# A change to a kernel

A Trainium2 kernel in Tile for eight cores. Each change is traced through the code before it is run; then its result is given, and at the end why.

## The inputs

From the reference program:

~~~python
kernel_name = 'mk_adj_ffn_d1_adj_r2_e00a68'
~~~

The reference program's inputs, by name, type and shape, before any split over the cores:

~~~text
x: bfloat16 [10000, 128]
adj: bfloat16 [10000, 10000]
L0_gnn_item_feat: bfloat16 [10000, 128]
L0_gnn_W_item: bfloat16 [128, 128]
L0_gnn_b_item: bfloat16 [128]
L0_gnn_W_user: bfloat16 [128, 128]
L0_gnn_b_user: bfloat16 [128]
L0_ffn_gate_w: bfloat16 [128, 8]
L0_ffn_gate_b: bfloat16 [8]
L0_ffn_w1: bfloat16 [8, 128, 512]
L0_ffn_b1: bfloat16 [8, 512]
L0_ffn_w2: bfloat16 [8, 512, 128]
L0_ffn_b2: bfloat16 [8, 128]
~~~

## The kernel

This version passes the check below. Lines that stand in the diff are not repeated here, as marked.

~~~python
import concourse.bass as bass
from concourse import mybir
DT = mybir.dt
ACTF = mybir.ActivationFunctionType
OP = mybir.AluOpType
AX = mybir.AxisListType
ET = mybir.EngineType
BF, F32, U32, I32 = DT.bfloat16, DT.float32, DT.uint32, DT.int32
N, D, F, E = 10000, 128, 512, 8
CAP = 1563
Q = 2496
NB = 39
REM = N - 4 * Q
NCH = 10
# ... lines 15 to 21 stand in the diff
    return (1024 * k, 128) if k < 9 else (9216, 98)
def kernel(tc, ins, outs):
    nc = tc.nc
    adj = ins["adj"]
    feat = ins["L0_gnn_item_feat"]
    x = ins["x"]
    out = outs[0]
    pid = nc.sync.snap(nc.sync.partition_id())
    base128 = nc.sync.snap(pid * 128)
    base98 = nc.sync.snap(pid * 98)
    def row_slice(k, lo=0, n=None):
        b, r = rows_of(k)
        return bass.ds((base128 if k < 9 else base98) + (b + lo), r if n is None else n)
# ... lines 35 to 61 stand in the diff
            k, p = divmod(i, NP)
            t = natp.tile([128, 4, PB * 64], BF, name="nat")
            nats[i] = t
            if k == 9:
                nc.gpsimd.memset(t[:, 3].bitcast(U32), 0)
            for a in range(4):
                cols = slice(a * Q + p * PB * 64, a * Q + (p + 1) * PB * 64)
                P = slice(32 * a, 32 * a + 32)
                if k < 9:
                    nc.sync.dma_start(
                        out=t[P], in_=adj[row_slice(k), cols].rearrange("(g s) c -> s g c", s=32)
                    )
                else:
                    nc.sync.dma_start(
# ... lines 76 to 113 stand in the diff
            es = slice(4 * h, 4 * h + 4)
            nc.sync.dma_start(out=w1[:, es], in_=ins["L0_ffn_w1"][es].rearrange("e d f -> d e f"))
            nc.sync.dma_start(
                out=w2[:, es].rearrange("p e c d -> p e (c d)"),
                in_=ins["L0_ffn_w2"][es].rearrange("e (p c) d -> p e (c d)", c=4),
            )
        onesf = cp.tile([128, 128], F32, name="onesf")
        nc.gpsimd.memset(onesf[:], 1.0)
        idf = cp.tile([128, 128], F32, name="idf")
# ... lines 123 to 143 stand in the diff
        xsT = cp.tile([128, 1024], BF, name="xsT")
        nc.gpsimd.memset(xsT[:], 0.0)
# ... lines 146 to 158 stand in the diff
            if flip[0]:
# ... lines 160 to 204 stand in the diff
            st = wp.tile([128, 6], F32, name="st")
            nc.vector.bn_stats(st[:], src)
            mv = wp.tile([128, 2], F32, name="mv", bufs=4)
            nc.vector.bn_aggr(mv[:], st[:])
            rs = wp.tile([128, 1], F32, name="rs", bufs=4)
# ... lines 210 to 321 stand in the diff
            slot = wp.tile([128, 4], F32, name="slot")
# ... lines 323 to 329 stand in the diff
            nc.vector.tensor_scalar(slot[:, 0:nt], slot[:, 0:nt], -1.0, None, op0=OP.add)
# ... lines 331 to 365 stand in the diff
                if c == 0:
                    hids[e] = wp.tile([128, 4, 512], BF, name="hid")
                p1 = f1p.tile([128, 512], F32, name="f1")
                nc.tensor.matmul(
                    p1[:].shape_from_register(wreg[e]), lhsT=w1[:, e, c::4],
                    rhs=xsE[:, e].shape_from_register(wreg[e]), start=True, stop=True,
                )
                nc.scalar.activation(
                    hids[e][:, c].shape_from_register(areg[e]), p1[:].shape_from_register(areg[e]),
                    ACTF.Relu, bias=b1[:, e, c : c + 1],
                )
            def ff2(e, c):
                if c == 0:
                    pys[e] = yp.tile([128, 512], F32, name="y")
                nc.tensor.matmul(
                    pys[e][:].shape_from_register(wreg[e]), lhsT=w2[:, e, c],
                    rhs=hids[e][:, c].shape_from_register(wreg[e]), start=(c == 0), stop=(c == 3),
                )
                if c == 3:
                    nc.scalar.activation(
                        xsE[:, e].shape_from_register(areg[e]),
                        pys[e][:].shape_from_register(areg[e]), ACTF.Identity, bias=b2T[:, e : e + 1],
                    )
                    ceng.tensor_copy(ysT[:, bass.ds(base[e], 512)], xsE[:, e])
            for e in range(E + 1):
                for c in range(4):
                    if e < E:
# ... lines 393 to 523 stand in the diff
~~~

## The check

Each version is built for the chip and then run in the instruction-level simulator with its race detector on. The run must end, and the outputs must be finite and agree with the reference within bounds. A version can fail by a data race, a semaphore race, a deadlock, NaN or inf, wrong values, a read of memory that it has not written, or a refusal by the build. The simulator fills memory that was never written with NaN and refuses most reads of bytes that still belong to an earlier tile. Tile gives a tile its slot at its first write; tiles of one tag take their slots in the order in which the code first writes them, while other ready work may be reordered; a deadlock over slots is found when the kernel is built. The race detector takes semaphore waits and drains, with what follows from them, as order. Queue order serves between TensorE's matmuls and transposes, except in the row-tile case below; on another engine it does not order a compute instruction's write after an earlier compute instruction's read, whatever the distance. It also counts as data races, when nothing orders them, two engines on one PSUM bank and 32-partition quadrant, reads included; two matmuls from different row tiles of one tiling mode into one bank and quadrant; and two Pool instructions in which different Q7 cores both read or both write the same 16 partitions, the cores being counted from each operand's start partition. A wait on an engine's compute instruction covers its earlier compute instructions. Most reads of SBUF or PSUM bytes last written under another tensor's name are refused, padding included.

## Change 1, to the kernel above

~~~diff
--- before.py
+++ after.py
@@ -15,7 +15,10 @@
 NP = 3
 PB = NB // NP
 FMAX = 3.4028234663852886e38
-BATCHES = ((0, 1, 2, 3), (4, 5, 6, 7), (8, 9))
+BATCHES = ((0, 1, 2, 3), (4, 5, 6, 7))
+DENSE = (8, 9)
+NA = 8
+W = 2 * D + 2
 def input_shard_spec():
     return {}
 def rows_of(k):
@@ -35,27 +38,24 @@
     with (
         tc.sbuf_pool(name="const", bufs=1) as cp,
         tc.sbuf_pool(name="nat", bufs=7) as natp,
-        tc.sbuf_pool(name="tt", bufs=4) as ttp,
+        tc.sbuf_pool(name="tt", bufs=3) as ttp,
         tc.sbuf_pool(name="work", bufs=2) as wp,
         tc.psum_pool(name="acc", bufs=2) as accp,
-        tc.psum_pool(name="f1", bufs=3) as f1p,
+        tc.psum_pool(name="f1", bufs=2) as f1p,
         tc.psum_pool(name="y", bufs=1) as yp,
+        tc.psum_pool(name="yd", bufs=1) as ydp,
         tc.psum_pool(name="tp", bufs=2) as tpp,
         tc.manual_schedule(engines={ET.PE, ET.DVE, ET.Activation, ET.SP}),
     ):
-        wi = cp.tile([128, 128], BF, name="wi")
-        wu = cp.tile([128, 128], BF, name="wu")
-        bi = cp.tile([1, 4, 128], BF, name="bi")
-        frem = cp.tile([REM, 128], BF, name="frem")
-        nc.scalar.dma_start(out=wi[:], in_=ins["L0_gnn_W_item"][:, :])
-        fn = cp.tile([128, NB, 2, D], BF, name="fn", tag="big")
+        fn = cp.tile([128, NB, W], BF, name="fn")
+        nc.gpsimd.memset(fn[:, :, 0:1], 1.0)
+        nc.gpsimd.memset(fn[:, :, W - 1 : W], 1.0)
         def load_f(i):
             b0, b1 = i * PB, (i + 1) * PB
             for a in range(4):
                 src = feat[a * Q : (a + 1) * Q, :].rearrange("(b q e) k -> q b (e k)", q=32, e=2)
                 (nc.scalar if a % 2 else nc.sync).dma_start(
-                    out=fn[32 * a : 32 * a + 32, b0:b1].rearrange("q b e k -> q b (e k)"),
-                    in_=src[:, b0:b1],
+                    out=fn[32 * a : 32 * a + 32, b0:b1, 1 : W - 1], in_=src[:, b0:b1]
                 )
         nats = {}
         def load_nat(i):
@@ -76,38 +76,47 @@
                         out=t[P, 0:3], in_=adj[row_slice(k, 0, 96), cols].rearrange("(g s) c -> s g c", s=32)
                     )
                     nc.sync.dma_start(out=t[32 * a : 32 * a + 2, 3], in_=adj[row_slice(k, 96, 2), cols])
-        load_f(0)
-        load_f(1)
-        load_f(2)
-        load_nat(0)
         xin = cp.tile([128, NCH, D], BF, name="xin")
         rem = cp.tile([128, NCH, REM], BF, name="rem")
         nc.gpsimd.memset(xin[:, 9], 0.0)
         nc.gpsimd.memset(rem[:, 9], 0.0)
+        wi = cp.tile([128, 128], BF, name="wi")
+        wu = cp.tile([128, 128], BF, name="wu")
+        frem = cp.tile([REM, W // 2 + 1], BF, name="frem")
+        nc.gpsimd.memset(frem[:], 0.0)
+        nc.gpsimd.memset(frem[:, 0:1], 1.0)
+        nc.gpsimd.dma_start(out=frem[:, 1 : D + 1], in_=feat[4 * Q : N, :])
+        nc.gpsimd.dma_start(out=wu[:], in_=ins["L0_gnn_W_user"][:, :])
+        nc.gpsimd.dma_start(out=wi[:], in_=ins["L0_gnn_W_item"][:, :])
+        load_nat(0)
+        load_f(0)
+        nc.sync.dma_start(
+            out=rem[:, 0:9],
+            in_=adj[0:9216, 4 * Q : N].rearrange("(k c p) d -> (c p) k d", c=8, p=128)[bass.ds(base128, 128)],
+        )
         nc.sync.dma_start(
             out=xin[:, 0:9],
             in_=x[0:9216, :].rearrange("(k c p) d -> (c p) k d", c=8, p=128)[bass.ds(base128, 128)],
         )
+        load_nat(1)
+        load_f(1)
+        load_nat(2)
+        load_f(2)
         nc.sync.dma_start(out=xin[:98, 9], in_=x[row_slice(9), :])
-        nc.sync.dma_start(
-            out=rem[:, 0:9],
-            in_=adj[0:9216, 4 * Q : N].rearrange("(k c p) d -> (c p) k d", c=8, p=128)[bass.ds(base128, 128)],
-        )
         nc.sync.dma_start(out=rem[:98, 9], in_=adj[row_slice(9), 4 * Q : N])
-        nc.gpsimd.dma_start(out=wu[:], in_=ins["L0_gnn_W_user"][:, :])
-        for i in range(4):
-            nc.gpsimd.dma_start(out=bi[:, i], in_=ins["L0_gnn_b_item"][:].unsqueeze(0))
-        nc.gpsimd.dma_start(out=frem[:], in_=feat[4 * Q : N, :])
-        bu_h = cp.tile([128, 1], BF, name="bu_h")
-        nc.gpsimd.dma_start(out=bu_h[:], in_=ins["L0_gnn_b_user"][:].unsqueeze(1))
+        bias3_h = cp.tile([3, D], BF, name="bias3_h")
+        nc.gpsimd.dma_start(out=bias3_h[0:2], in_=ins["L0_gnn_b_item"][:].partition_broadcast(2))
+        nc.gpsimd.dma_start(out=bias3_h[2:3], in_=ins["L0_gnn_b_user"][:].unsqueeze(0))
         gw_h = cp.tile([128, E], BF, name="gw_h")
         nc.gpsimd.dma_start(out=gw_h[:], in_=ins["L0_ffn_gate_w"][:, :])
-        gb_h = cp.tile([128, E], BF, name="gb_h")
-        nc.gpsimd.dma_start(out=gb_h[:], in_=ins["L0_ffn_gate_b"][:].partition_broadcast(128))
+        gb_h = cp.tile([1, E], BF, name="gb_h")
+        nc.gpsimd.dma_start(out=gb_h[:], in_=ins["L0_ffn_gate_b"][:].unsqueeze(0))
         b1_h = cp.tile([128, E, 4], BF, name="b1_h")
         nc.gpsimd.dma_start(out=b1_h[:], in_=ins["L0_ffn_b1"].rearrange("e (p c) -> p e c", c=4))
         b2_h = cp.tile([E, D], BF, name="b2_h")
         nc.gpsimd.dma_start(out=b2_h[:], in_=ins["L0_ffn_b2"][:, :])
+        b2r = cp.tile([1, E, D], BF, name="b2r")
+        nc.gpsimd.dma_start(out=b2r[:].rearrange("p e d -> p (e d)"), in_=ins["L0_ffn_b2"].rearrange("e d -> (e d)").unsqueeze(0))
         w1 = cp.tile([128, E, F], BF, name="w1")
         w2 = cp.tile([128, E, 4, D], BF, name="w2")
         def load_w(h):
@@ -123,21 +132,21 @@
         nc.gpsimd.affine_select(idf[:], onesf[:], pattern=[[1, 128]], compare_op=OP.is_equal, fill=0.0, base=0, channel_multiplier=-1)
         idb = cp.tile([128, 128], BF, name="idb")
         nc.gpsimd.tensor_copy(idb[:], idf[:])
+        mhalf = cp.tile([128, 1], F32, name="mhalf")
+        nc.gpsimd.memset(mhalf[:], -0.5)
         tri = cp.tile([128, 128], BF, name="tri")
         nc.gpsimd.affine_select(tri[:], onesf[:], pattern=[[1, 128]], compare_op=OP.is_ge, fill=0.0, base=0, channel_multiplier=-1)
         oneb = cp.tile([128, 128], BF, name="oneb")
         nc.gpsimd.memset(oneb[:], 1.0)
-        mhalf = cp.tile([128, 1], F32, name="mhalf")
-        nc.gpsimd.memset(mhalf[:], -0.5)
         ioti = cp.tile([128, 512], I32, name="ioti")
         nc.gpsimd.iota(ioti[:], pattern=[[1, 512]], base=0, channel_multiplier=0)
         iot = cp.tile([128, 512], F32, name="iot")
         nc.gpsimd.tensor_copy(iot[:], ioti[:])
-        bu = cp.tile([128, 1], F32, name="bu")
-        nc.gpsimd.tensor_copy(bu[:], bu_h[:])
+        bias3 = cp.tile([3, D], F32, name="bias3")
+        nc.gpsimd.tensor_copy(bias3[:], bias3_h[:])
         gw = cp.tile([128, E], F32, name="gw")
         nc.gpsimd.tensor_copy(gw[:], gw_h[:])
-        gb = cp.tile([128, E], F32, name="gb")
+        gb = cp.tile([1, E], F32, name="gb")
         nc.gpsimd.tensor_copy(gb[:], gb_h[:])
         b1 = cp.tile([128, E, 4], F32, name="b1")
         nc.gpsimd.tensor_copy(b1[:], b1_h[:])
@@ -146,13 +155,32 @@
         xsE = cp.tile([128, E, 512], BF, name="xsE")
         ysT = cp.tile([128, 1024], BF, name="ysT")
         nc.gpsimd.memset(ysT[:], 0.0)
+        rsT = cp.tile([3, 2, 128], F32, name="rsT")
+        nc.gpsimd.memset(rsT[:], 1.0)
+        KE = NA * E
+        eqm = cp.tile([KE, E], F32, name="eqm")
+        nc.gpsimd.memset(eqm[:], 0.0)
+        for k in range(NA):
+            nc.gpsimd.affine_select(eqm[:], eqm[:], pattern=[[-1, E]], compare_op=OP.not_equal, fill=1.0, base=-E * k, channel_multiplier=1)
+        ltm = cp.tile([KE, NA + 1], F32, name="ltm")
+        nc.gpsimd.affine_select(ltm[:], onesf[:KE, : NA + 1], pattern=[[E, NA + 1]], compare_op=OP.is_gt, fill=0.0, base=0, channel_multiplier=-1)
+        eqk = cp.tile([KE, NA + 1], F32, name="eqk")
+        nc.gpsimd.affine_select(eqk[:], onesf[:KE, : NA + 1], pattern=[[E, NA + 1]], compare_op=OP.is_gt, fill=0.0, base=E, channel_multiplier=-1)
+        nc.gpsimd.tensor_tensor(eqk[:], eqk[:], ltm[:], op=OP.subtract)
+        mlt = cp.tile([KE, NA + 1, E], F32, name="mlt")
+        meq = cp.tile([KE, NA + 1, E], F32, name="meq")
+        for dst, src in ((mlt, ltm), (meq, eqk)):
+            nc.gpsimd.tensor_tensor(
+                dst[:], src[:].unsqueeze(2).to_broadcast([KE, NA + 1, E]),
+                eqm[:].unsqueeze(1).to_broadcast([KE, NA + 1, E]), op=OP.mult,
+            )
+        mk = cp.tile([KE, 16], F32, name="mk")
+        nc.gpsimd.memset(mk[:, 0:8], 1.0)
+        nc.gpsimd.memset(mk[:, 8:16], 0.0)
+        ppid = nc.gpsimd.snap(nc.gpsimd.partition_id())
+        mpid = cp.tile([KE, 8], F32, name="mpid")
+        nc.gpsimd.tensor_copy(mpid[:], mk[:, bass.ds(8 - ppid, 8)])
         tr = nc.tensor.transpose
-        wT = cp.tile([128, 2, 128], BF, name="wT")
-        pw = tpp.tile([128, 1024], BF, name="tp")
-        tr(pw[:, 0:128], wi[:], idb[:])
-        nc.scalar.copy(wT[:, 0], pw[:, 0:128])
-        h = cp.tile([128, NB * 2, D], BF, name="h")
-        fnf = fn[:].rearrange("p b e k -> p (b e) k")
         flip = [0]
         def evac(dst, src):
             flip[0] ^= 1
@@ -160,45 +188,18 @@
                 nc.vector.tensor_copy(dst, src)
             else:
                 nc.scalar.copy(dst, src)
-        groups = [(g0, min(4, 2 * NB - g0)) for g0 in range(0, 2 * NB, 4)]
-        fts = {}
-        def h_transpose(j):
-            g0, n = groups[j]
-            pt = f1p.tile([128, 4, 128], BF, name="f1")
-            for i in range(n):
-                tr(pt[:, i], fnf[:, g0 + i], idb[:])
-            ft = wp.tile([128, 4, 128], BF, name="ft", bufs=3)
-            evac(ft[:, :n], pt[:, :n])
-            fts[j] = ft
-        def h_multiply(j):
-            g0, n = groups[j]
-            ph = tpp.tile([128, 4, 128], F32, name="tp")
-            nc.tensor.matmul(ph[:, :n], lhsT=oneb[0:1, :], rhs=bi[:, :n], start=True, stop=False)
-            for i in range(n):
-                nc.tensor.matmul(ph[:, i], lhsT=fts[j][:, i], rhs=wT[:, 0], start=False, stop=(i == n - 1))
-            evac(h[:, g0 : g0 + n], ph[:, :n])
-        h_transpose(0)
-        h_transpose(1)
-        for j in range(len(groups)):
-            if j + 2 < len(groups):
-                h_transpose(j + 2)
-            h_multiply(j)
-        hrem = cp.tile([REM, D], BF, name="hrem")
-        pr = f1p.tile([128, 1024], BF, name="f1")
-        tr(pr[:, :REM], frem[:], idb[:REM, :REM])
-        frT = wp.tile([128, REM], BF, name="frT")
-        nc.scalar.copy(frT[:], pr[:, :REM])
-        ph = tpp.tile([128, 128], F32, name="tp")
-        nc.tensor.matmul(ph[:REM, :], lhsT=oneb[0:1, :REM], rhs=bi[:, 0], start=True, stop=False)
-        nc.tensor.matmul(ph[:REM, :], lhsT=frT[:], rhs=wT[:, 0], start=False, stop=True)
-        nc.scalar.copy(hrem[:], ph[:REM, :])
-        pw = tpp.tile([128, 1024], BF, name="tp")
-        tr(pw[:, 0:128], wu[:], idb[:])
-        nc.scalar.copy(wT[:, 1], pw[:, 0:128])
+        wiT = cp.tile([128, 128], F32, name="wiT")
+        wuT = cp.tile([128, 128], BF, name="wuT")
         b2T = cp.tile([128, E], F32, name="b2T")
-        pw = tpp.tile([128, 1024], BF, name="tp")
-        tr(pw[:, 0:E], b2_h[:], idb[:E, :E])
-        nc.scalar.copy(b2T[:], pw[:, 0:E])
+        def weights_gen():
+            pw = tpp.tile([128, 1024], BF, name="tp")
+            tr(pw[:, 0:128], wi[:], idb[:])
+            tr(pw[:, 128:256], wu[:], idb[:])
+            tr(pw[:, 256 : 256 + E], b2_h[:], idb[:E, :E])
+            nc.scalar.copy(wiT[:], pw[:, 0:128])
+            nc.scalar.copy(wuT[:], pw[:, 128:256])
+            nc.scalar.copy(b2T[:], pw[:, 256 : 256 + E])
+            yield 1
         xhT = cp.tile([128, NCH, 128], BF, name="xhT")
         remT = cp.tile([REM, NCH, 128], BF, name="remT")
         def ln_stats(src):
@@ -210,112 +211,200 @@
             nc.gpsimd.tensor_scalar(rs[:], mv[:, 1:2], 1e-5, None, op0=OP.add)
             nc.gpsimd.tensor_tensor(rs[:], rs[:], mhalf[:], op=OP.pow)
             return mv, rs
-        def ln_apply(dst, src, mv, rs):
-            nc.vector.tensor_scalar(dst, src, mv[:, 0:1], rs[:], op0=OP.subtract, op1=OP.mult)
+        def rem_step(k):
+            pt = tpp.tile([128, 1024], BF, name="tp")
+            tr(pt[:REM, 128:256], rem[:, k], idb[:])
+            nc.scalar.copy(remT[:, k], pt[:REM, 128:256])
         def prep_gen(k):
             mv, rs = ln_stats(xin[:, k])
-            yield
+            yield 2
             xh = wp.tile([128, D], BF, name="xh")
-            ln_apply(xh[:], xin[:, k], mv, rs)
-            yield
+            nc.gpsimd.tensor_scalar(xh[:], xin[:, k], mv[:, 0:1], rs[:], op0=OP.subtract, op1=OP.mult)
+            yield 14
             pt = tpp.tile([128, 1024], BF, name="tp")
             tr(pt[:, 0:128], xh[:], idb[:])
-            tr(pt[:REM, 128:256], rem[:, k], idb[:])
             nc.scalar.copy(xhT[:, k], pt[:, 0:128])
-            nc.scalar.copy(remT[:, k], pt[:REM, 128:256])
+            yield 1
         x1 = cp.tile([128, NCH, D], F32, name="x1")
         z = cp.tile([128, NCH, D], F32, name="z")
-        xnb = cp.tile([128, NCH, D], BF, name="xnb")
-        oh = cp.tile([128, NCH, 2 * E], BF, name="oh")
+        xnb = cp.tile([128, NA, D], BF, name="xnb")
+        oh = cp.tile([128, 2, NCH, E], BF, name="oh")
+        ohu = cp.tile([128, len(DENSE), E], U32, name="ohu")
         prb = cp.tile([128, NCH], F32, name="prb")
         rank = cp.tile([128, NCH], F32, name="rank")
-        cnt = cp.tile([1, NCH, E], F32, name="cnt")
-        nc.gpsimd.memset(oh[:, 9], 0.0)
+        nc.gpsimd.memset(oh[:, 0, 9], 0.0)
         accs = {}
-        def transpose_piece(i):
-            tt = ttp.tile([128, 4, PB, 32], U32, name="tt")
+        def transpose_piece(i, half):
+            if half == 0:
+                tts[i] = ttp.tile([128, PB, 4, 32], U32, name="tt")
+            b = slice(0, 7) if half == 0 else slice(7, PB)
             nc.vector.transpose(
-                out=tt[:].rearrange("p g b s -> p g (b s)"), in_=nats[i][:].bitcast(U32)
-            )
-            return tt[:].bitcast(BF).rearrange("p g b (s e) -> p g b s e", e=2)
-        def main_gen(i, ttb):
+                out=tts[i][:, b], in_=nats[i][:].bitcast(U32).rearrange("p g (b w) -> p b g w", w=32)[:, b]
+            )
+        tts = {}
+        def main_gen(i):
             k, p = divmod(i, NP)
+            ttb = tts[i][:].bitcast(BF).rearrange("p b g (s e) -> p b (g s) e", e=2)
             if p == 0:
-                accs[k] = accp.tile([128, 4, 32], F32, name="acc")
-                nc.tensor.matmul(accs[k][:], lhsT=wT[:, 1], rhs=xhT[:, k], start=True, stop=False)
-                nc.tensor.matmul(accs[k][:], lhsT=hrem[:], rhs=remT[:, k], start=False, stop=False)
+                accs[k] = accp.tile([128, W // 2 + 1], F32, name="acc")
+                nc.tensor.matmul(accs[k][:], lhsT=remT[:, k], rhs=frem[:], start=True, stop=False)
             for b in range(PB):
                 for e in range(2):
-                    j = 2 * (p * PB + b) + e
+                    j = p * PB + b
                     nc.tensor.matmul(
-                        accs[k][:], lhsT=h[:, j], rhs=ttb[:, :, b, :, e], start=False, stop=(j == 2 * NB - 1)
+                        accs[k][:, e : e + D + 1], lhsT=ttb[:, b, :, e],
+                        rhs=fn[:, j, e * (D + 1) : (e + 1) * (D + 1)],
+                        start=False, stop=(j == NB - 1 and e == 1),
                     )
                 yield
         def post_gen(k):
             r = rows_of(k)[1]
-            gT = wp.tile([128, 128], F32, name="gT")
-            nc.scalar.activation(gT[:], accs[k][:].rearrange("p g s -> p (g s)"), ACTF.Relu, bias=bu[:])
-            yield
+            ag = wp.tile([128, W // 2 + 1], F32, name="ag")
+            nc.scalar.copy(ag[:], accs[k][:])
+            yield 5
+            pa = tpp.tile([128, 256], F32, name="tp")
+            tr(pa[0:2, 128:256], ag[:, 0 : D + 2 : D + 1], idf[:])
+            tr(pa[:, 0:128], ag[:, 1 : D + 1], idf[:])
+            nc.scalar.copy(rsT[0:2, k % 2], pa[0:2, 128:256])
+            agT = wp.tile([128, 128], F32, name="agT")
+            nc.scalar.copy(agT[:], pa[:, 0:128])
+            yield 6
             px = tpp.tile([128, 128], F32, name="tp")
-            tr(px[:], gT[:], idf[:])
-            nc.vector.tensor_tensor(x1[:, k], px[:], xin[:, k], op=OP.add)
+            nc.tensor.matmul(px[:], lhsT=xhT[:, k], rhs=wuT[:], start=True, stop=False)
+            nc.tensor.matmul(px[:], lhsT=rsT[:, k % 2], rhs=bias3[:], start=False, stop=False)
+            nc.tensor.matmul(px[:], lhsT=agT[:], rhs=wiT[:], start=False, stop=True)
+            yield 2
+            nc.vector.scalar_tensor_tensor(x1[:, k], px[:], 0.0, xin[:, k], op0=OP.max, op1=OP.add)
             mv, rs = ln_stats(x1[:, k])
-            yield
+            yield 5
             xn = wp.tile([128, D], F32, name="xn")
-            ln_apply(xn[:], x1[:, k], mv, rs)
-            nc.gpsimd.tensor_copy(xnb[:, k], xn[:])
-            yield
+            nc.vector.tensor_scalar(xn[:], x1[:, k], mv[:, 0:1], rs[:], op0=OP.subtract, op1=OP.mult)
+            if k < NA:
+                nc.gpsimd.tensor_copy(xnb[:, k], xn[:])
+            yield 11
             pn = tpp.tile([128, 128], F32, name="tp")
             tr(pn[:], xn[:], idf[:])
             xnT = wp.tile([128, 128], F32, name="xnT")
             nc.scalar.copy(xnT[:], pn[:])
-            yield
+            if k in DENSE:
+                xnTb = wp.tile([128, 128], BF, name="xnTb")
+                nc.scalar.copy(xnTb[:], pn[:])
+                start(dense_gen(k, xnTb), ("dense", k), 5)
+            yield 6
             pl = tpp.tile([128, 512], F32, name="tp")
-            nc.tensor.matmul(pl[:, 0:E], lhsT=xnT[:], rhs=gw[:], start=True, stop=True)
+            nc.tensor.matmul(pl[:, 0:E], lhsT=xnT[:], rhs=gw[:], start=True, stop=False)
+            nc.tensor.matmul(pl[:, 0:E], lhsT=onesf[0:1, :], rhs=gb[:], start=False, stop=True)
             lg = wp.tile([128, E], F32, name="lg")
-            nc.vector.tensor_tensor(lg[:], pl[:, 0:E], gb[:], op=OP.add)
+            nc.scalar.copy(lg[:], pl[:, 0:E])
+            yield 3
             mx = wp.tile([128, 8], F32, name="mx")
             nc.vector.max(mx[:], lg[:])
             ix = wp.tile([128, 8], U32, name="ix")
             nc.vector.max_index(ix[:], mx[:], lg[:])
             ixf = wp.tile([128, 1], F32, name="ixf")
             nc.vector.tensor_copy(ixf[:], ix[:, 0:1])
-            nc.vector.tensor_scalar(oh[:r, k, 0:E], iot[:r, 0:E], ixf[:r], None, op0=OP.is_equal)
-            nc.vector.tensor_scalar(oh[:r, k, E : 2 * E], iot[:r, 0:E], ixf[:r], None, op0=OP.is_gt)
+            nc.vector.tensor_scalar(oh[:r, 0, k], iot[:r, 0:E], ixf[:r], None, op0=OP.is_equal)
+            if k in DENSE:
+                nc.vector.tensor_scalar(ohu[:, k - NA], iot[:, 0:E], ixf[:], None, op0=OP.is_equal)
+            else:
+                nc.vector.tensor_scalar(oh[:r, 1, k], iot[:r, 0:E], ixf[:r], None, op0=OP.is_gt)
             ng = wp.tile([128, 1], F32, name="ng")
             nc.gpsimd.tensor_scalar(ng[:], mx[:, 0:1], -1.0, None, op0=OP.mult)
-            yield
             ex = wp.tile([128, E], F32, name="ex")
             se = wp.tile([128, 1], F32, name="se")
+            yield 8
             nc.scalar.activation(ex[:], lg[:], ACTF.Exp, bias=ng[:], accum_out=se[:])
+            yield 4
             pc = tpp.tile([128, 512], F32, name="tp")
-            nc.tensor.matmul(pc[:, 0:E], lhsT=tri[:], rhs=oh[:, k, 0:E], start=True, stop=True)
-            nc.tensor.matmul(pc[0:1, 16 : 16 + E], lhsT=oneb[:, 0:1], rhs=oh[:, k, 0:E], start=True, stop=True)
-            nc.scalar.copy(cnt[:, k], pc[0:1, 16 : 16 + E])
+            nc.tensor.matmul(pc[:, 0:E], lhsT=tri[:], rhs=oh[:, 0, k], start=True, stop=True)
+            yield 2
             junk = wp.tile([128, E], F32, name="junk")
             nc.vector.scalar_tensor_tensor(
-                junk[:], pc[:, 0:E], 1.0, oh[:, k, 0:E], op0=OP.mult, op1=OP.mult, accum_out=rank[:, k : k + 1]
+                junk[:], pc[:, 0:E], 1.0, oh[:, 0, k], op0=OP.mult, op1=OP.mult, accum_out=rank[:, k : k + 1]
             )
             nc.vector.reciprocal(prb[:, k : k + 1], se[:])
+        def nan_to_num(dst, yb):
+            fin = wp.tile([128, D], U32, name="fin")
+            nc.vector.tensor_scalar(fin[:], yb, 0.0, 0.0, op0=OP.mult, op1=OP.is_equal)
+            t1 = wp.tile([128, D], F32, name="t1")
+            nc.gpsimd.tensor_scalar(t1[:], yb, FMAX, 1e4, op0=OP.is_gt, op1=OP.mult)
+            t2 = wp.tile([128, D], F32, name="t2")
+            nc.gpsimd.tensor_scalar(t2[:], yb, -FMAX, -1e4, op0=OP.is_lt, op1=OP.mult)
+            nc.gpsimd.tensor_tensor(dst, t1[:], t2[:], op=OP.add)
+            return fin
+        def dense_gen(k, xnTb):
+            last = k == NCH - 1
+            hids, pys = {}, {}
+            ysel = wp.tile([128, D], F32, name="ysel")
+            nc.gpsimd.memset(ysel[:], 0.0)
+            def ff1(e):
+                hids[e] = wp.tile([128, 4, 128], BF, name="hidd", bufs=4)
+                p1 = f1p.tile([128, 512], F32, name="f1")
+                for c in range(4):
+                    nc.tensor.matmul(p1[:, 128 * c : 128 * c + 128], lhsT=w1[:, e, c::4], rhs=xnTb[:], start=True, stop=True)
+                for c in range(4):
+                    src = p1[:, 128 * c : 128 * c + 128]
+                    if c % 2 if last else c == 3:
+                        nc.vector.tensor_scalar(hids[e][:, c], src, b1[:, e, c : c + 1], 0.0, op0=OP.add, op1=OP.max)
+                    else:
+                        nc.scalar.activation(hids[e][:, c], src, ACTF.Relu, bias=b1[:, e, c : c + 1])
+            def ff2(e):
+                if e % 4 == 0:
+                    pys[e // 4] = ydp.tile([128, 512], F32, name="yd")
+                    nc.tensor.matmul(
+                        pys[e // 4][:], lhsT=oneb[0:1, :], rhs=b2r[:, e : e + 4].rearrange("p e d -> p (e d)"),
+                        start=True, stop=False,
+                    )
+                py = pys[e // 4][:, D * (e % 4) : D * (e % 4) + D]
+                for c in range(4):
+                    nc.tensor.matmul(py, lhsT=hids[e][:, c], rhs=w2[:, e, c], start=False, stop=(e % 4 == 3 and c == 3))
+            def select(h):
+                for e in range(4 * h, 4 * h + 4):
+                    nc.vector.copy_predicated(
+                        ysel[:], ohu[:, k - NA, e : e + 1].to_broadcast([128, D]), pys[h][:, D * (e % 4) : D * (e % 4) + D]
+                    )
+            ff1(0)
+            yield 3
+            ff1(1)
+            for e in range(2, E):
+                yield 4
+                ff1(e)
+                yield 3
+                ff2(e - 2)
+                if e == 5:
+                    yield 2
+                    select(0)
+            yield 3
+            ff2(6)
+            yield 3
+            ff2(7)
+            select(1)
+            yb = wp.tile([128, D], F32, name="yb")
+            nc.vector.tensor_scalar(yb[:], ysel[:], prb[:, k : k + 1], None, op0=OP.mult)
+            fin = nan_to_num(z[:, k], yb[:])
+            yield 3
+            nc.vector.copy_predicated(z[:, k], fin[:], yb[:])
         def batch_gen(bi_):
             ks = BATCHES[bi_]
             nt = len(ks)
-            ceng = nc.vector if bi_ == len(BATCHES) - 1 else nc.gpsimd
+            ceng = nc.gpsimd
             T = 128 * nt
             run = wp.tile([128, 4, E], BF, name="run")
-            tot = wp.tile([128, 2 * E], BF, name="tot")
-            nc.gpsimd.tensor_tensor(tot[:], oh[:, ks[0]], oh[:, ks[1]], op=OP.add)
+            tot = wp.tile([128, 2, E], BF, name="tot")
+            nc.gpsimd.tensor_tensor(tot[:], oh[:, :, ks[0]], oh[:, :, ks[1]], op=OP.add)
             for k in ks[2:]:
-                nc.gpsimd.tensor_tensor(tot[:], tot[:], oh[:, k], op=OP.add)
-            nc.gpsimd.tensor_copy(run[:, 0], tot[:, E : 2 * E])
+                nc.gpsimd.tensor_tensor(tot[:], tot[:], oh[:, :, k], op=OP.add)
+            nc.gpsimd.tensor_copy(run[:, 0], tot[:, 1])
             for i in range(1, nt):
-                nc.gpsimd.tensor_tensor(run[:, i], run[:, i - 1], oh[:, ks[i - 1], 0:E], op=OP.add)
+                nc.gpsimd.tensor_tensor(run[:, i], run[:, i - 1], oh[:, 0, ks[i - 1]], op=OP.add)
+            yield 12
             ps = tpp.tile([128, 512], F32, name="tp")
-            nc.tensor.matmul(ps[:, 0 : 2 * E], lhsT=oneb[:], rhs=tot[:], start=True, stop=True)
+            nc.tensor.matmul(ps[:, 0 : 2 * E], lhsT=oneb[:], rhs=tot[:].rearrange("p h e -> p (h e)"), start=True, stop=True)
             nc.tensor.matmul(
                 ps[:, 64 : 64 + nt * E], lhsT=oneb[:], rhs=run[:, 0:nt].rearrange("p i e -> p (i e)"),
                 start=True, stop=True,
             )
+            yield 2
             reg_i = wp.tile([1, 2 * E], I32, name="reg_i")
             nc.vector.tensor_scalar(reg_i[:, 0:E], ps[0:1, 0:E], 1.0, None, op0=OP.max)
             nc.vector.tensor_copy(reg_i[:, E : 2 * E], ps[0:1, E : 2 * E])
@@ -323,7 +412,7 @@
             for i, k in enumerate(ks):
                 junk = wp.tile([128, E], F32, name="junk")
                 nc.vector.scalar_tensor_tensor(
-                    junk[:], ps[:, 64 + i * E : 64 + (i + 1) * E], 1.0, oh[:, k, 0:E],
+                    junk[:], ps[:, 64 + i * E : 64 + (i + 1) * E], 1.0, oh[:, 0, k],
                     op0=OP.mult, op1=OP.mult, accum_out=slot[:, i : i + 1],
                 )
             nc.vector.tensor_tensor(slot[:, 0:nt], slot[:, 0:nt], rank[:, ks[0] : ks[0] + nt], op=OP.add)
@@ -331,35 +420,37 @@
             perm = wp.tile([128, 4, 512], BF, name="perm", bufs=1)
             for i in range(nt):
                 nc.gpsimd.tensor_scalar(perm[:, i, 0:T], iot[:, 0:T], slot[:, i : i + 1], None, op0=OP.is_equal)
-            yield
-            yield
-            _, vals = nc.values_load_multi_w_load_instructions(
-                reg_i[:, :], engines=[ET.PE, ET.Activation, ceng.engine], min_val=0, max_val=512,
-                skip_runtime_bounds_check_because="counts and prefix counts of at most 512 tokens",
+            yield 30
+            why = "counts and prefix counts of at most 512 tokens"
+            _, wid = nc.values_load_multi_w_load_instructions(
+                reg_i[:, 0:E], engines=[ET.PE, ET.Activation], min_val=1, max_val=512, skip_runtime_bounds_check_because=why
+            )
+            _, base = nc.values_load_multi_w_load_instructions(
+                reg_i[:, E : 2 * E], engines=[ceng.engine], min_val=0, max_val=512, skip_runtime_bounds_check_because=why
             )
             wreg, areg = [], []
             for e in range(E):
                 pr_ = nc.tensor.shape_register(8 * bi_ + e)
-                nc.tensor.move_shape([pr_], [[(1, vals[e])]])
+                nc.tensor.move_shape([pr_], [[(1, wid[e])]])
                 ar_ = nc.scalar.shape_register(8 * bi_ + e)
-                nc.scalar.move_shape([ar_], [[(1, vals[e])]])
+                nc.scalar.move_shape([ar_], [[(1, wid[e])]])
                 wreg.append(pr_)
                 areg.append(ar_)
-            base = vals[E : 2 * E]
+            yield 4
             pd = f1p.tile([128, 512], F32, name="f1")
             for i, k in enumerate(ks):
                 nc.tensor.matmul(pd[:, 0:T], lhsT=xnb[:, k], rhs=perm[:, i, 0:T], start=(i == 0), stop=(i == nt - 1))
             nc.scalar.copy(xsT[:, 0:T], pd[:, 0:T])
             for e in range(E):
                 ceng.tensor_copy(xsE[:, e], xsT[:, bass.ds(base[e], 512)])
-            yield
+            yield 3
             permT = wp.tile([128, 4, 4, 128], BF, name="permT", bufs=1)
             for j in range(nt):
                 pt = tpp.tile([128, 1024], BF, name="tp")
                 for i in range(nt):
                     tr(pt[:, 128 * i : 128 * i + 128], perm[:, i, 128 * j : 128 * j + 128], idb[:])
-                evac(permT[:, j, 0:nt].rearrange("p i t -> p (i t)"), pt[:, 0:T])
-                yield
+                nc.scalar.copy(permT[:, j, 0:nt].rearrange("p i t -> p (i t)"), pt[:, 0:T])
+                yield 4
             hids = {}
             pys = {}
             def ff1(e, c):
@@ -393,131 +484,153 @@
                         ff1(e, c)
                     if e > 0:
                         ff2(e - 1, c)
-                    yield
+                    yield 2
+            yield 14
             ys = wp.tile([128, 4, D], BF, name="ys", bufs=1)
             pt = tpp.tile([128, 1024], BF, name="tp")
             for j in range(nt):
                 tr(pt[:, 128 * j : 128 * j + 128], ysT[:, 128 * j : 128 * j + 128], idb[:])
-            evac(ys[:, 0:nt].rearrange("p j d -> p (j d)"), pt[:, 0:T])
-            yield
+            nc.scalar.copy(ys[:, 0:nt].rearrange("p j d -> p (j d)"), pt[:, 0:T])
+            yield 6
             for i, k in enumerate(ks):
                 po = tpp.tile([128, 512], F32, name="tp")
                 for j in range(nt):
                     nc.tensor.matmul(po[:, 0:D], lhsT=permT[:, j, i], rhs=ys[:, j], start=(j == 0), stop=(j == nt - 1))
                 yb = wp.tile([128, D], F32, name="yb")
                 nc.scalar.activation(yb[:], po[:, 0:D], ACTF.Copy, scale=prb[:, k : k + 1])
-                fin = wp.tile([128, D], U32, name="fin")
-                nc.vector.tensor_scalar(fin[:], yb[:], 0.0, 0.0, op0=OP.mult, op1=OP.is_equal)
-                t1 = wp.tile([128, D], F32, name="t1")
-                nc.gpsimd.tensor_scalar(t1[:], yb[:], FMAX, 1e4, op0=OP.is_gt, op1=OP.mult)
-                t2 = wp.tile([128, D], F32, name="t2")
-                nc.gpsimd.tensor_scalar(t2[:], yb[:], -FMAX, -1e4, op0=OP.is_lt, op1=OP.mult)
-                nc.gpsimd.tensor_tensor(z[:, k], t1[:], t2[:], op=OP.add)
-                yield
+                yield 2
+                fin = nan_to_num(z[:, k], yb[:])
+                yield 8
                 nc.vector.copy_predicated(z[:, k], fin[:], yb[:])
-                yield
+                yield 1
+        pos = cp.tile([128, NCH], F32, name="pos")
+        mine = cp.tile([128, NCH, D], BF, name="mine")
+        basA = cp.tile([128, NA + 1, E], F32, name="basA")
+        def positions(k0, n, ready):
+            q = n * E
+            ncol = n + 1 if k0 == 0 else n
+            pq = tpp.tile([128, 512], F32, name="tp")
+            nc.tensor.matmul(pq[:q, 0:1], lhsT=oh[:, 0, k0 : k0 + n].rearrange("p k e -> p (k e)"), rhs=oneb[:, 0:1], start=True, stop=True)
+            cnt = wp.tile([KE, 1], F32, name="cnt")
+            nc.scalar.copy(cnt[:q], pq[:q, 0:1])
+            allc = cp.tile([q, 8, 1], F32, name=f"allc{k0}")
+            with tc.collective(replica_groups=[list(range(8))], shared_outs=[allc[:]], sems=1) as cc:
+                (recv,) = cc.sems
+                cc.remote_dma_broadcast_einops(allc[:], cnt[:q], remote_sem=recv, repeat="R p f -> S p R f")
+                cc.wait_inc(recv, 16, acquire=[allc[:]])
+            yield ready
+            tl = wp.tile([KE, 2], F32, name="tl")
+            junk = wp.tile([KE, 8], F32, name="junk8")
+            al = allc[:].rearrange("p c f -> p (c f)")
+            nc.vector.tensor_reduce(tl[:q, 0:1], al, axis=AX.X, op=OP.add)
+            nc.vector.scalar_tensor_tensor(junk[:q], al, 1.0, mpid[:q], op0=OP.mult, op1=OP.mult, accum_out=tl[:q, 1:2])
+            R = wp.tile([KE, NA + 1, E], F32, name="R")
+            nc.vector.tensor_scalar(R[:q, :ncol], mlt[:q, :ncol], tl[:q, 0:1], None, op0=OP.mult)
+            nc.vector.scalar_tensor_tensor(R[:q, :ncol], meq[:q, :ncol], tl[:q, 1:2], R[:q, :ncol], op0=OP.mult, op1=OP.add)
+            yield 6
+            pb = tpp.tile([128, 512], F32, name="tp")
+            nc.tensor.matmul(
+                pb[:, 0 : ncol * E], lhsT=onesf[:q, :], rhs=R[:q, :ncol].rearrange("p k e -> p (k e)"), start=True, stop=True
+            )
+            yield 2
+            bs = basA if k0 == 0 else wp.tile([128, NCH - NA, E], F32, name="bsB", bufs=1)
+            pbv = pb[:, 0 : ncol * E].rearrange("p (k e) -> p k e", e=E)
+            if k0 == 0:
+                nc.vector.tensor_copy(bs[:], pbv)
+            else:
+                nc.vector.tensor_tensor(bs[:], pbv, basA[:, NA : NA + 1].to_broadcast([128, n, E]), op=OP.add)
+            ohs = wp.tile([128, NA, E], F32, name="ohs", bufs=1)
+            ks = slice(k0, k0 + n)
+            nc.vector.tensor_tensor(ohs[:, :n], oh[:, 0, ks], bs[:, :n], op=OP.mult)
+            nc.vector.tensor_reduce(pos[:, ks], ohs[:, :n], axis=AX.X, op=OP.add)
+            nc.vector.tensor_tensor(pos[:, ks], pos[:, ks], rank[:, ks], op=OP.add)
+            nc.vector.tensor_scalar(pos[:, ks], pos[:, ks], float(CAP), None, op0=OP.is_le)
+            yield 1
+        def finish_gen(ks):
+            for k in ks:
+                nc.vector.scalar_tensor_tensor(mine[:, k], z[:, k], pos[:, k : k + 1], x1[:, k], op0=OP.mult, op1=OP.add)
+                yield 1
+        def send(k0, n):
+            every = cp.tile([128, 8, n, D], BF, name=f"every{k0}")
+            with tc.collective(replica_groups=[list(range(8))], shared_outs=[every[:]], sems=1) as cc:
+                (recv,) = cc.sems
+                cc.remote_dma_broadcast_einops(
+                    every[:].rearrange("p c k d -> p c (k d)"), mine[:, k0 : k0 + n].rearrange("p k d -> p (k d)"),
+                    remote_sem=recv, repeat="R p f -> S p R f",
+                )
+                cc.wait_inc(recv, 16, acquire=[every[:]])
+            yield 1
+            for k in range(k0, k0 + n):
+                b, r = rows_of(k)
+                (nc.sync if k % 2 else nc.scalar).dma_start(
+                    out=out[b : b + 8 * r, :].rearrange("(c p) d -> p c d", p=r), in_=every[:r, :, k - k0]
+                )
         NI = NCH * NP
-        for k in range(2):
-            for _ in prep_gen(k):
-                pass
-        coarse, fine = [], []
-        def advance(lst):
-            for g in list(lst):
-                try:
-                    next(g)
-                except StopIteration:
-                    lst.remove(g)
-                    done(g)
-        tags = {}
-        def done(g):
-            kind, n = tags.pop(id(g))
+        active, flags, keep = [], set(), []
+        def start(g, tag, delay=1):
+            keep.append(g)
+            active.append([delay, g, tag])
+        def tick():
+            for it in list(active):
+                it[0] -= 1
+                if it[0] <= 0:
+                    try:
+                        it[0] = next(it[1]) or 1
+                    except StopIteration:
+                        active.remove(it)
+                        done(it[2])
+        def done(tag):
+            flags.add(tag)
+            kind, n = tag
             if kind == "post":
-                for bi_, ks in enumerate(BATCHES):
-                    if n == ks[-1] and bi_ < len(BATCHES) - 1:
-                        start(fine, batch_gen(bi_), ("batch", bi_))
-        keep = []
-        def start(lst, g, tag):
-            tags[id(g)] = tag
-            keep.append(g)
-            lst.append(g)
-        LOOK = 5
-        for i in range(1, LOOK):
+                for b_, ks in enumerate(BATCHES):
+                    if n == ks[-1]:
+                        start(batch_gen(b_), ("batch", b_))
+                if n == NA - 1:
+                    start(positions(0, NA, 60), ("pos", 0))
+                if n == NCH - 1:
+                    start(positions(NA, NCH - NA, 1), ("pos", 1))
+            if kind in ("batch", "pos", "dense"):
+                for b_, ks in enumerate(BATCHES):
+                    if {("batch", b_), ("pos", 0)} <= flags and ("fin0", b_) not in flags:
+                        flags.add(("fin0", b_))
+                        start(finish_gen(ks), ("fin", b_))
+                if {("pos", 1)} | {("dense", k) for k in DENSE} <= flags and "fin1" not in flags:
+                    flags.add("fin1")
+                    start(finish_gen(DENSE), ("fin", "dense"))
+            if kind == "fin":
+                if {("fin", b_) for b_ in range(len(BATCHES))} <= flags and "sendA" not in flags:
+                    flags.add("sendA")
+                    start(send(0, NA), ("sent", 0))
+                if n == "dense":
+                    start(send(NA, NCH - NA), ("sent", 1))
+        LOOK = 6
+        for i in range(3, LOOK):
             load_nat(i)
-        ttbs = {0: transpose_piece(0)}
+        rem_step(0)
+        start(weights_gen(), ("w", 0), 20)
+        for i in range(1):
+            transpose_piece(i, 0)
+            transpose_piece(i, 1)
         for i in range(NI):
             k, p = divmod(i, NP)
             if i + LOOK < NI:
                 load_nat(i + LOOK)
-            if i == 3:
+            if i == 2:
                 load_w(0)
-            if i == 5:
+            if i == 4:
                 load_w(1)
-            if p == 0 and k + 2 < NCH:
-                start(coarse, prep_gen(k + 2), ("prep", k + 2))
+            if p == 1:
+                start(prep_gen(k), ("prep", k))
+                if k + 1 < NCH:
+                    rem_step(k + 1)
             if i + 1 < NI:
-                ttbs[i + 1] = transpose_piece(i + 1)
-            for _ in main_gen(i, ttbs.pop(i)):
-                advance(fine)
+                transpose_piece(i + 1, 0)
+            for s, _ in enumerate(main_gen(i)):
+                if s == 5 and i + 1 < NI:
+                    transpose_piece(i + 1, 1)
+                tick()
             if p == NP - 1:
-                start(coarse, post_gen(k), ("post", k))
-            advance(coarse)
-        while coarse or fine:
-            advance(coarse)
-            advance(fine)
-        allc = cp.tile([1, 8, NCH * E], F32, name="allc")
-        with tc.collective(replica_groups=[list(range(8))], shared_outs=[allc[:]], sems=1) as cc:
-            (recv,) = cc.sems
-            cc.remote_dma_broadcast_einops(
-                allc[:], cnt[:].rearrange("p k e -> p (k e)"), remote_sem=recv, repeat="R p f -> S p R f"
-            )
-            cc.wait_inc(recv, 16, acquire=[allc[:]])
-        for _ in batch_gen(len(BATCHES) - 1):
-            pass
-        tot = cp.tile([1, NCH, E], F32, name="tot")
-        nc.vector.tensor_reduce(
-            tot[:].rearrange("p k e -> p (k e)"), allc[:].rearrange("p c f -> p f c"), axis=AX.X, op=OP.add
-        )
-        vpid = nc.vector.snap(nc.vector.partition_id())
-        mk = cp.tile([1, 16], F32, name="mk")
-        nc.vector.memset(mk[:, 0:8], 1.0)
-        nc.vector.memset(mk[:, 8:16], 0.0)
-        mpid = cp.tile([1, 8], F32, name="mpid")
-        nc.vector.tensor_copy(mpid[:], mk[:, bass.ds(8 - vpid, 8)])
-        lowm = cp.tile([1, 8, NCH * E], F32, name="lowm")
-        nc.vector.tensor_tensor(lowm[:], allc[:], mpid[:].unsqueeze(2).to_broadcast([1, 8, NCH * E]), op=OP.mult)
-        bs = cp.tile([1, NCH, E], F32, name="bs")
-        nc.vector.tensor_reduce(
-            bs[:].rearrange("p k e -> p (k e)"), lowm[:].rearrange("p c f -> p f c"), axis=AX.X, op=OP.add
-        )
-        pre = cp.tile([1, NCH, E], F32, name="pre")
-        nc.vector.memset(pre[:, 0], 0.0)
-        for k in range(1, NCH):
-            nc.vector.tensor_tensor(pre[:, k], pre[:, k - 1], tot[:, k - 1], op=OP.add)
-        nc.vector.tensor_tensor(bs[:], bs[:], pre[:], op=OP.add)
-        pbs = tpp.tile([128, 512], F32, name="tp")
-        nc.tensor.matmul(
-            pbs[:, 0 : NCH * E], lhsT=onesf[0:1, :], rhs=bs[:].rearrange("p k e -> p (k e)"), start=True, stop=True
-        )
-        ohs = cp.tile([128, NCH, E], F32, name="ohs")
-        nc.vector.tensor_tensor(
-            ohs[:], oh[:, :, 0:E], pbs[:, 0 : NCH * E].rearrange("p (k e) -> p k e", e=E), op=OP.mult
-        )
-        pos = cp.tile([128, NCH], F32, name="pos")
-        nc.vector.tensor_reduce(pos[:], ohs[:], axis=AX.X, op=OP.add)
-        nc.vector.tensor_tensor(pos[:], pos[:], rank[:], op=OP.add)
-        nc.vector.tensor_scalar(pos[:], pos[:], float(CAP), None, op0=OP.is_le)
-        mine = cp.tile([128, NCH * D], BF, name="mine")
-        for k in range(NCH):
-            nc.vector.scalar_tensor_tensor(
-                mine[:, k * D : (k + 1) * D], z[:, k], pos[:, k : k + 1], x1[:, k], op0=OP.mult, op1=OP.add
-            )
-        every = cp.tile([128, 8, NCH * D], BF, name="every", tag="big")
-        with tc.collective(replica_groups=[list(range(8))], shared_outs=[every[:]], sems=1) as cc:
-            (recv,) = cc.sems
-            cc.remote_dma_broadcast_einops(every[:], mine[:], remote_sem=recv, repeat="R p f -> S p R f")
-            cc.wait_inc(recv, 16, acquire=[every[:]])
-        for c in range(8):
-            ev = every[:, c].rearrange("p (k d) -> p k d", d=D)
-            eng = nc.sync if c % 2 else nc.scalar
-            eng.dma_start(out=out[0:9216, :].rearrange("(k c p) d -> c p k d", c=8, p=128)[c], in_=ev[:, 0:9])
-            eng.dma_start(out=out[9216 + 98 * c : 9216 + 98 * c + 98, :], in_=ev[:98, 9])
+                start(post_gen(k), ("post", k))
+        while active:
+            tick()
~~~

### Trace

1. The hunks in order:
 - Constants: BATCHES loses (8, 9), which become `DENSE`; NA=8, W=258.
 - Pools: `tt` 4→3, `f1` 3→2, new PSUM pool `yd` with bufs=1. `fn` is now [128, 39, 258] with columns of ones at 0 and 257.
 - Loads: reordered; `frem` [16, 130], `bias3_h`, one-row `gb_h`, new `b2r`.
 - Constants on Pool: `bias3`, `rsT`, `eqm`, `ltm`, `eqk`, `mlt`, `meq`, `mk`, `mpid`.
 - The projection `h` is removed; `weights_gen`, `rem_step` and a new `prep_gen` appear.
 - Main: `tts` written in two halves, `accs[k]` [128, 130], swapped operands.
 - Post: `ag`, `pa`, `px`, with yields carrying tick counts.
 - New `dense_gen` (tags `hidd`, `f1`, `yd`), `nan_to_num`, `positions`, `finish_gen`, `send` (two collectives of counts, two of rows).
 - Driver: one `active` list, `tick()`, LOOK=6.

2. PSUM banks: `acc` 2, `f1` 2, `y` 1, `yd` 1, `tp` 2, in all 8. The Trainium skill's PSUM page gives 8 banks of 2 KiB per partition. The widest tiles are 512 fp32 or 1024 bf16, one bank each. The pools fit.

3. SBUF per partition. Const pool: `fn` 20124, `every0` 16384, `every8` 4096, `w1` and `w2` 16384, `xsE` 8192, `x1` and `z` 10240, `xhT` and `remT` 5120, `xin` and `mine` 5120; with the smaller tiles about 105.6 kB. `nat` is 7 × 6656 = 46592 and `tt` 3 × 6656 = 19968. Work is about 33.5 kB (`hid` 8192, `hidd` 4096, `perm` 4096, `permT` 4096 and the rest). The total is near 205.7 kB against about 212,800 bytes usable, more than 5 KiB of room. No space fault.

4. Does the swapped accumulation compute the right sums? `accs[k][:, e : e + D + 1]` with `fn[:, j, e * (D + 1) : (e + 1) * (D + 1)]`: e=0 puts ones into column 0 and even rows into 1..128; e=1 puts odd rows into 1..128 and ones into 129. The first matmul, with `frem[:]`, covers all 130 columns with start=True; its column 0 is 1.0 and its column 129 zero from the memset. Column pairing: feature row a*Q + 64b + 2q + e sits on partition 32a+q, and the transposed U32 pair gives the same q and e. The step closes with `ag[:, 0 : D + 2 : D + 1]`, which picks columns 0 and 129, the two row sums whose bias rows are both `b_item`.

5. Are rows of `rsT` written before use? `memset(rsT[:], 1.0)` fills all three; row 2 stays 1.0 and meets `b_user`, while rows 0 and 1 are copied from `pa[0:2, 128:256]`. `pa` has 256 columns. Closed.

6. Slots of `nat` and `tt`: at iteration i, `load_nat(i + LOOK)` takes the slot of nat i-1 (7 slots), whose second half was transposed during iteration i-2. For i=1, nat 7 takes nat 0's slot; nat 0 was transposed before the loop. `tts[i+1]` takes the slot of `tts[i-2]`, whose matmuls precede it. No cycle.

7. `tp` tiles held across a yield are `px`, `pc`, `ps` and `pb`, two ticks each; all others are written and read with no yield between. A single held tile leaves the other slot for short tiles. Whether two held ones ever coincide with a third needs the full tick table; it stays open here.

8. `yd` has one slot. When is its tile held? In `dense_gen`, `ff2(e)` takes a tile at `e % 4 == 0`; the tile is read last by `select`. Ticks counted from the first resumption:
 - t=0 ff1(0); t=3 ff1(1); t=7 ff1(2); t=10 ff2(0), which takes the first `yd`.
 - t=14 ff1(3); t=17 ff2(1); t=21 ff1(4); t=24 ff2(2); t=28 ff1(5); t=31 ff2(3); t=33 select(0), which ends the first tile.
 - t=37 ff1(6); t=40 ff2(4), which takes the second `yd`; t=44 ff1(7); t=47 ff2(5); t=50 ff2(6); t=53 ff2(7) and select(1).
 Within one generator this is sound: the tile of t=40 comes after select(0) at t=33.

9. Do the generators for k=8 and k=9 overlap? `start(post_gen(k), ...)` runs after the `main_gen` of i=26 and of i=29. Between them are the ticks of i=27, 28 and 29. Each `main_gen` yields once per b in `range(PB)`, PB = 39 // 3 = 13, and each yield is one `tick()`: 39 ticks. The yields of `post_gen` do not depend on k, `start(dense_gen(k, xnTb), ("dense", k), 5)` has a constant delay, and `while active: tick()` goes on at the same rate. Dense 9 therefore runs exactly 39 ticks behind dense 8.

10. Dense 9 reaches ff2(0) at 39 + 10 = 49 on dense 8's clock. At that tick dense 8 holds its second `yd` tile: taken at 40, with ff2(6) at 50, ff2(7) and select(1) at 53 still to be traced. The code thus writes, on TensorE, first dense 9's bias matmul into `pys[0]` and afterwards dense 8's matmuls into `pys[1]`.

11. Can this resolve? The new tile gets the only `yd` slot once every access of dense 8's tile is done. Those accesses include the matmuls of ff2(6) and ff2(7), which stand after the waiting matmul in the TensorE order. `tc.manual_schedule(engines={ET.PE, ...})` names PE, so its order is taken as the code's. DVE's `select(1)` needs these matmuls too. Nothing can step past the wait: a cycle over one slot, independent of timing on the chip since both positions are fixed at build.

12. Does an adjacent tag show the same squeeze? `hidd` has 4 slots. At t=44 dense 8 allocates hid 7 while hid 5 (read at 47), hid 6 (read at 50) and dense 9's hids 0 and 1 (allocated at 39 and 42, read at 49 and 56) are still to be read. That is five for four slots. The ScalarE write of hid 7 then waits for ff2(5), three ticks later on TensorE; that alone may resolve, if no TensorE instruction between needs later ScalarE work. It is the weaker finding.

13. Remaining places, briefly. `ohu` and `fin` are U32 predicates, as `copy_predicated` had before. The two reads in `select` take `pys` as the single PSUM tensor input. `eqm` and the mask tiles are written on Pool before use; `mpid` reads `mk[:, 8 - ppid ...]`, within 16 for ppid 0..7. `permT` with bufs=1: batch 0's last use comes near tick 193 of its clock and batch 1's first write near 156 + 52 = 208, so those do not cross. `y` is taken and released inside one expert. Nothing there fails before the slot cycle.

14. Weighing: the `yd` cycle is certain on the printed code, since tick 49 precedes tick 50, and it is met when the kernel is built. The `hidd` squeeze and the open `tp` coincidence, if real, are also waits over slots and point the same way. Values, space and operand legality traced clean where followed. The forecast is a deadlock over slots in the dense experts of chunks 8 and 9.

Verdict before the run: it deadlocks (chance of passing: 7 in 100).

### Result

The version deadlocked.

~~~text
concourse.bass_interp.DeadlockException: Deadlock detected!
Tile hidd_2644 (needed by I-2650, InstActivation from kernel.py::350) is waiting for a slot of tag 'hidd' (without tag= or offset=, a tile's tag is its name) of pool 'work' (bufs=4); all of that tag's slots are held by hidd_2533, hidd_2570, hidd_2588, hidd_2616.
Tile f1_2667 (needed by I-2668, InstMatmult from kernel.py::460) is waiting for a slot of tag 'f1' (without tag= or offset=, a tile's tag is its name) of pool 'f1' (bufs=2); all of that tag's slots are held by f1_2645, f1_2657.
If the tiles on a line above must be live at the same time, raise bufs= for their tag or give some of them another tag.
Core 0, ins I-2651, InstActivation from kernel.py::350 deadlocked waiting for instruction I-2650, InstActivation from kernel.py::350 to start in instruction I-2651
Core 0, ins I-2652, InstActivation from kernel.py::350 deadlocked waiting for instruction I-2651, InstActivation from kernel.py::350 to start in instruction I-2652
Core 0, ins I-2653, InstTensorScalarPtr from kernel.py::348 deadlocked waiting for instruction I-2652, InstActivation from kernel.py::350 to complete in instruction I-2653
Core 0, ins I-2653, InstTensorScalarPtr from kernel.py::348 deadlocked waiting for instruction I-2650, InstActivation from kernel.py::350 to complete in instruction I-2653
Core 0, ins I-2663, InstTensorScalarPtr from kernels/tile_own_3a2
~~~

## Trying a fix

Step 12 names the squeeze: `hidd_2644` is dense 8's hid 7. It holds `f1_2645`; dense 9's `f1_2657` queues behind it, and batch 1's matmul I-2668, ahead of `ff2(5)`, finds no `f1` slot. Delaying dense 9 also cures steps 10 and 11's `yd` overlap.

~~~diff
--- before.py
+++ after.py
@@ -290,5 +290,5 @@
                 xnTb = wp.tile([128, 128], BF, name="xnTb")
                 nc.scalar.copy(xnTb[:], pn[:])
-                start(dense_gen(k, xnTb), ("dense", k), 5)
+                start(dense_gen(k, xnTb), ("dense", k), 5 if k == NA else 20)
             yield 6
             pl = tpp.tile([128, 512], F32, name="tp")
~~~

Dense 9 now first resumes at tick 54 of dense 8's clock, after `select(1)` at 53. At most three `hidd` tiles and one `yd` tile are then live. Two `xnTb` and two `ysel` tiles fit their two slots, and no space is added. Dense 9 ends before batch 1 takes `yb` and `fin`. The remaining risk is a fault in the collectives or the values that the deadlock hid. Chance of passing: 77 in 100.

The patched version passed the check.

The run confirms that starting dense 9 later lets the kernel build and pass; the patched version was not run on a chip. It does not separate the `hidd` crossing from the `yd` one, as one delay removes both. The patch cures the fault for the check. It gives up the overlap of the two dense generators, except that dense 8's last copy, at 56, comes after dense 9's start at 54. By the printed ticks, a delay of 10 instead of 20 would start dense 9 at 44, keep at most four `hidd` tiles live and put dense 9's first `yd` request at 54, after `select(1)` at 53; that was not run.

## Why change 1 failed

The rule that decides the case is that a tile waits until its tag has a free slot, which the message states; `tc.manual_schedule` keeps TensorE and ScalarE in the code's order, so neither can pass the wait. The call that the trace leaves out is dense 9's ff1(2) at 46. Its drain lies behind the stalled activation on ScalarE, so both `f1` slots stay held when batch 1's first ff1 comes at tick 47. That matmul stands before ff2(5) because batch 1 stands before dense 8 in `active`. Before the change no `hidd` tag existed, chunks 8 and 9 went through one batch, and `f1` had three slots.

On a chip. The build stops while the instructions are being ordered, so no program exists and nothing reaches a chip.

The trace in hindsight. Deadlock was the right forecast, reached by another cause: steps 10 and 11 rest on `yd`, which the message never names. Step 12 found the reported tag, with correct ticks, but closed it as "the weaker finding" without looking at `f1`, whose two slots fill at 44 and 46. Step 14 is false in its ranking, "The `hidd` squeeze ... if real": it is real, and its cycle closes by tick 47, before the `yd` request at 49. The `yd` crossing stands by the printed order but, against step 14, is not the wait that stopped the build; the patched version keeps the single `yd` slot and removes the overlap. Step 7's doubt over `tp` is not what stopped the build either; the patched version passed with two `tp` slots, though with other timing for dense 9.

To carry over. When two copies of a generator sharing bounded tags are started a fixed number of ticks apart, write both tick tables on one clock and count live tiles of every shared tag, then follow a full tag through the next tag it keeps held and through other generators using that tag.
